# A change to a kernel

A Trainium2 kernel in raw Bass for eight cores. Each change is traced through the code before it is run; then its result is given, and at the end why.

## The inputs

From the reference program:

~~~python
kernel_name = 'mk_prb_d1_jaxref_4096_4121f2'
def setup_inputs(seed: int = 0):
    np.random.seed(seed)
    _w = jnp.asarray
    def _L0_attn_setup():
        import jax, jax.numpy as jnp
        import numpy as np
        EMB = 4096
        HEADS = 32
        SCALE = 4
        D = EMB // HEADS
        HKV = HEADS // SCALE
        B, S = (2, 2048)
        key = jax.random.key(seed)
        ks = jax.random.split(key, 7)
        std = 0.02
        return {'x': jax.random.normal(ks[0], (B, S, EMB), jnp.float32), 'Wq': jax.random.normal(ks[1], (EMB, D, HEADS), jnp.float32) * std, 'bq': jnp.zeros((D, HEADS), jnp.float32), 'Wk': jax.random.normal(ks[2], (EMB, D, HKV), jnp.float32) * std, 'bk': jnp.zeros((D, HKV), jnp.float32), 'Wv': jax.random.normal(ks[3], (EMB, D, HKV), jnp.float32) * std, 'bv': jnp.zeros((D, HKV), jnp.float32)}
    _L0_attn_in = _L0_attn_setup()
    def _L0_ffn_setup():
        import jax, jax.numpy as jnp
        import numpy as np
        LORA_RANK = 16
        LORA_ALPHA = 16
        LORA_SCALE = LORA_ALPHA / LORA_RANK
        key = jax.random.key(seed)
        k1, k2, k3, k4, k5 = jax.random.split(key, 5)
        B, S, D_IN, D_OUT, N_LORA, R = (8, 2048, 4096, 4096, 3, LORA_RANK)
        std = 1.0 / np.sqrt(D_IN)
        x = jax.random.normal(k1, (B, S, D_IN), dtype=jnp.float32)
        weight = jax.random.truncated_normal(k2, -3.0, 3.0, (D_OUT, D_IN), dtype=jnp.float32) * std
        bias = jax.random.normal(k3, (D_OUT,), dtype=jnp.float32) * 0.01
        lora_A = jax.random.normal(k4, (N_LORA, R, D_IN), dtype=jnp.float32) * std
        lora_B = jax.random.normal(k5, (N_LORA, D_OUT, R), dtype=jnp.float32) * 0.02
        lora_start_indices = jnp.arange(4, dtype=jnp.int64) * 2
        return {'x': x, 'weight': weight, 'bias': bias, 'lora_A': lora_A, 'lora_B': lora_B, 'lora_start_indices': lora_start_indices}
    _L0_ffn_in = _L0_ffn_setup()
    _d = {
        "L0_attn_x": _L0_attn_in["x"],
        "L0_attn_Wq": _L0_attn_in["Wq"],
        "L0_attn_bq": _L0_attn_in["bq"],
        "L0_attn_Wk": _L0_attn_in["Wk"],
        "L0_attn_bk": _L0_attn_in["bk"],
        "L0_attn_Wv": _L0_attn_in["Wv"],
        "L0_attn_bv": _L0_attn_in["bv"],
        "L0_ffn_weight": _L0_ffn_in["weight"],
        "L0_ffn_bias": _L0_ffn_in["bias"],
        "L0_ffn_lora_A": _L0_ffn_in["lora_A"],
        "L0_ffn_lora_B": _L0_ffn_in["lora_B"],
        "L0_ffn_lora_start_indices": _L0_ffn_in["lora_start_indices"],
    }
    _x0 = _d["L0_attn_x"]
    _d["L0_attn_x"] = jax.random.normal(jax.random.fold_in(jax.random.key(seed), 1), (2, 4096, 4096), dtype=_x0.dtype)
    del _x0
    return _d
~~~

## The kernel

This version passes the check below. Parts that the changes do not touch are left out, as marked.

~~~python
from contextlib import ExitStack
import numpy as np
import concourse.bass as bass
import concourse.mybir as mybir
from concourse.bass_utils import run_bass_kernel_spmd
F32 = mybir.dt.float32
BF16 = mybir.dt.bfloat16
I32 = mybir.dt.int32
AF = mybir.ActivationFunctionType
ALU = mybir.AluOpType
AX = mybir.AxisListType.X
P = 128
TPC = 1024
NT = 8
CH = 32
NH = 32
NB = 64
# ... lines 18 to 27 stand in the diff
    at_step = []
# ... lines 29 to 35 stand in the diff
        step_of += [n] * (upto - done)
        for u in range(done, upto):
            if n >= ready_from[u % 2]:
# ... lines 39 to 44 stand in the diff
    xr_d = nc.dram_tensor("xr", [64, P, 512], F32, kind="ExternalInput").ap()
    wall = nc.dram_tensor("wall", [48, P, 4096], F32, kind="ExternalInput").ap()
    wq_d = nc.dram_tensor("wq", [64, P, 2048], F32, kind="ExternalInput").ap()
    bk_d = nc.dram_tensor("bk", [P, 1024], F32, kind="ExternalInput").ap()
    bq_d = nc.dram_tensor("bq", [P, 32], F32, kind="ExternalInput").ap()
    bv_d = nc.dram_tensor("bv", [P, 8], F32, kind="ExternalInput").ap()
    fb_d = nc.dram_tensor("fb", [P, 32], F32, kind="ExternalInput").ap()
    ah_d = nc.dram_tensor("ah", [P, CH * 64], F32, kind="ExternalInput").ap()
# ... lines 53 to 55 left out
    cst_d = nc.dram_tensor("cst", [P, 40], F32, kind="ExternalInput").ap()
    id_d = nc.dram_tensor("ident", [P, P], F32, kind="ExternalInput").ap()
    out_d = nc.dram_tensor("out", [64, P, 512], F32, kind="ExternalOutput").ap()
    scr_q = nc.dram_tensor("scr_q", [TPC, 8, P], BF16, kind="Internal").ap()
    scr_k = nc.dram_tensor("scr_k", [TPC, 8, P], BF16, kind="Internal").ap()
    scr_b = nc.dram_tensor("scr_b", [8, P], F32, kind="Internal").ap()
    top = {"at": (nc.sbuf_base + 31) // 32 * 32}
    def put(name, cols, dt, at):
        return nc.alloc_sbuf_tensor_at(name, [P, cols], dt, offset=at)
    def region(size):
        at = top["at"]
# ... lines 67 to 69 left out
    xnT = put("xnT", CH * TPC, BF16, region(65536))
    ring_at = region(65536)
    ring = [put(f"w{i}", 4096, BF16, ring_at + 8192 * i) for i in range(8)]
    v_at = region(18432)
    vall = put("vall", TPC * 9, BF16, v_at)
# ... lines 75 to 77 left out
    xaT = put("xaT", TPC, BF16, region(2048))
    cst = put("cst_sb", 40, F32, region(160))
    maskM = put("maskM", 32, BF16, region(64))
    ident = put("ident_sb", P, BF16, region(256))
    ones = put("ones", P, BF16, region(256))
    bv = put("bv_sb", 8, F32, region(32))
    bq = put("bq_sb", 32, F32, region(128))
    bqs = put("bqs", 8, F32, region(32))
    fb = put("fb_sb", 32, F32, region(128))
    hm = put("hm", 1, F32, region(32))
# ... lines 88 to 98 left out
    mTs = put("mTs", P, BF16, region(256))
    rden = [put(f"rden{i}", 16, F32, region(64)) for i in range(2)]
    lo_at = region(16384)
# ... lines 102 to 107 stand in the diff
    xt = [put("xt0", 4096, F32, stage_at), put("xt1", 4096, F32, stage_at + 16384),
          put("xt2", 4096, F32, v_at)]
    xn = [put("xn0", 4096, BF16, ring_at + 8192 * 6), put("xn1", 4096, BF16, ring_at + 8192 * 7)]
    qpl = [put(f"qpl{i}", 512, BF16, stage_at + 1024 * i) for i in range(2)]
    kpl = [put(f"kpl{i}", 512, BF16, stage_at + 2048 + 1024 * i) for i in range(2)]
    qp2 = [put(f"qp2{i}", 512, BF16, stage_at + 4096 + 1024 * i) for i in range(2)]
# ... lines 114 to 119 stand in the diff
    with ctx:
        def sem(name):
            return ctx.enter_context(nc.semaphore(name))
        sc = ctx.enter_context(nc.psum_tensor("sc", [P, 2048], F32))
        hi = [ctx.enter_context(nc.psum_tensor(f"pb{i}", [P, 512], F32)) for i in range(4, 8)]
        def bank(i):
            return sc[:, 512 * i:512 * (i + 1)] if i < 4 else hi[i - 4][:]
        s_xl = [sem(f"xl{i}") for i in range(3)]
        s_xr = [sem(f"xr{i}") for i in range(3)]
        s_w = [sem(f"wl{i}") for i in range(8)]
# ... lines 130 to 139 stand in the diff
        s_nmr = sem("nmr")
        s_nD = sem("nD")
        s_sel = sem("sel")
# ... lines 143 to 151 stand in the diff
        s_rden = sem("rden")
        s_att = sem("att")
        s_fev = sem("fev")
        s_add = sem("add")
        s_ln, s_rstd = sem("ln"), sem("rstd")
# ... lines 157 to 162 stand in the diff
        s_kq = sem("kq")
        s_xa = sem("xa")
        s_v = sem("v")
        s_fu = sem("fu")
        s_S, s_ST, s_AV, s_mt = sem("S"), sem("ST"), sem("AV"), sem("mt")
# ... lines 168 to 173 stand in the diff
            for tt in range(NT):
                if tt >= 3:
                    sy.wait_ge(s_nD, tt - 2)
                sy.dma_start(out=xt[tt % 3][:, 0:2048],
                             in_=x_in[tt * P:(tt + 1) * P, 0:2048]).then_inc(s_xl[tt % 3], 16)
            for q in range(64):
                if q == 0:
                    sy.wait_ge(s_nD, 7)
                    sy.wait_ge(s_nA, 7)
                elif q == 2:
                    sy.wait_ge(s_nD, 8)
                    sy.wait_ge(s_nA, 8)
                elif q >= 4:
                    sy.wait_ge(s_qsum, q - 3)
                sy.dma_start(out=stage[q % 4][:], in_=wq_d[q]).then_inc(s_sg[q % 4], 16)
            def unit_turn(u):
# ... lines 190 to 237 stand in the diff
            for s in range(4):
                g.dma_start(out=ring[s][:], in_=wall[s]).then_inc(s_w[s], 16)
            g.wait_ge(s_xl[0], 48)
            g.wait_ge(s_xr[0], 48)
            g.dma_start(out=ring[4][:], in_=wall[4]).then_inc(s_w[4], 16)
            g.wait_ge(s_xl[1], 48)
            g.wait_ge(s_xr[1], 48)
            g.dma_start(out=ring[5][:], in_=wall[5]).then_inc(s_w[5], 16)
            for s in range(2, 4):
                g.wait_ge(s_tr, 32)
                g.dma_start(out=ring[4 + s][:], in_=wall[4 + s]).then_inc(s_w[4 + s], 16)
            for j in range(8):
                if j < 3:
                    g.wait_ge(s_pw, j + 1)
                else:
                    g.wait_ge(s_v, 2 * (j - 2))
                g.dma_start(out=ring[j % 3][:], in_=wall[8 + j]).then_inc(s_w[j % 3], 16)
                if j == 2:
                    g.dma_start(out=aall[:], in_=ah_d).then_inc(s_ab, 16)
                    g.dma_start(out=brow[0:64, :], in_=bh_d).then_inc(s_ab, 16)
                    g.dma_start(out=brow[64:128, :], in_=bh_d).then_inc(s_ab, 16)
            def add_attention(group, lo, hi):
                j, half = group[0] // 8, group[0] % 2
                g.wait_ge(s_att, hi // 16)
                for u in group:
                    g.wait_ge(s_js[u % NBUF], 16 * (u // NBUF + 1))
                dst = out_d.rearrange("(h x) p t -> x p h t", x=2)[half][:, group[0] // 2:group[-1] // 2 + 1,
                                                                        lo - 512 * half:hi - 512 * half]
                src = att[:, j * TPC + lo:j * TPC + hi].unsqueeze(1).broadcast_to([P, len(group), hi - lo])
# ... lines 267 to 285 stand in the diff
        def _(t):
            t.wait_ge(s_id, 16)
            def transposes(tt):
                t.wait_ge(s_nD, tt + 1)
                t.wait_ge(s_nA, tt + 1)
                for k in range(4):
                    if tt >= 1:
                        t.wait_ge(s_tev, 4 * (tt - 1) + k + 1)
                    dst = bank(k).bitcast(BF16)
# ... lines 295 to 298 left out
            def first_keys(tt, s):
                if s == 0 and tt >= 4:
                    t.wait_ge(s_kqev, tt - 3)
# ... lines 302 to 304 left out
                for c in range(8):
                    cc = 8 * s + c
                    mm = t.matmul(bank(4 + tt % 4), xnT[:, cc * TPC + tt * P:cc * TPC + (tt + 1) * P],
# ... lines 308 to 322 left out
            for s in range(4):
                t.wait_ge(s_w[4 + s], 16)
                for tt in range(NT):
                    if s == 0 and tt < 4:
                        t.wait_ge(s_tev, 32)
                    elif s == 0:
                        t.wait_ge(s_kqev, tt + 1)
                    for c in range(8):
                        cc = 8 * s + c
                        mm = t.matmul(bank(tt), xnT[:, cc * TPC + tt * P:cc * TPC + (tt + 1) * P],
                                      ring[4 + s][:, c * 512:(c + 1) * 512], start=(cc == 0), stop=(cc == 31))
                    if s == 3:
# ... lines 335 to 364 stand in the diff
                if i == 0:
                    if half == 0:
# ... lines 367 to 374 stand in the diff
                             start=(i == 0), stop=False)
                else:
                    if u == 0:
# ... lines 378 to 419 stand in the diff
                    nxt = next(ff, None)
                    if nxt is not None:
                        ff_matmul(*nxt)
            feed(G0)
            t.wait_ge(s_const, 3)
            for n in range(STEPS):
                if n < NB:
                    hh, i = n // 4, n % 4
                    if i == 0:
                        t.wait_ge(s_ql[hh % 2], 16 * (hh // 2 + 1))
# ... lines 430 to 436 stand in the diff
                        t.wait_ge(s_max, n)
                    for g in range(4):
                        rows = slice(32 * g, 32 * g + 32)
                        t.matmul(bank(g), qpl[hh % 2][rows, i * P:(i + 1) * P],
                                 kblk[hh % 2][rows, i * 512:(i + 1) * 512], start=True, stop=True).then_inc(s_S, 1)
                feed(G1)
                if n % 8 == 7 and n < NB:
                    t.wait_ge(s_max, n + 1)
                    if n >= LAG + 3:
                        t.wait_ge(s_att, n - LAG - 2)
                    t.transpose(bank(4 + n % 2).bitcast(BF16)[:, 512:512 + P], mbuf[(n // 8) % 2][:],
                                ident[:]).then_inc(s_mt, 1)
                b = n - LAG
                if 0 <= b < NB:
                    hh, i = b // 4, b % 4
                    if i == 0:
                        t.wait_ge(s_k2[hh % 2], 16 * (hh // 2 + 1))
# ... lines 454 to 459 left out
                    for g in range(4):
                        rows = slice(32 * g, 32 * g + 32)
                        t.matmul(bank(g), kp2[hh % 2][rows, i * P:(i + 1) * P],
                                 qblk[hh % 2][rows, i * 512:(i + 1) * 512], start=True, stop=False)
                    for g in range(4):
                        rows = slice(32 * g, 32 * g + 32)
# ... lines 466 to 468 left out
                if 0 <= b < NB:
# ... lines 470 to 474 left out
                    for a in range(16):
                        tok = 16 * b + a
                        av = t.matmul(bank(4 + b % 2)[:, 9 * a:9 * a + 9], ex[b % 2][:, a * P:(a + 1) * P],
                                      vall[:, tok * 9:tok * 9 + 9], start=True, stop=True)
                    av.then_inc(s_AV, 1)
                feed(G2)
            feed(33 * 64)
        @block.scalar
        def _(a):
            for tt in range(3):
# ... lines 485 to 495 stand in the diff
                                .rearrange("(s p) j d -> p s (j d)", s=2),
                                in_=qkv[e % 4][:].rearrange("p (s w) -> p s w", s=2)).then_inc(s_qkst[e % 4], 16)
            for tt in range(NT):
# ... lines 499 to 501 left out
                a.activation(lnv[:], mv[tt % 2][:, 1:2], AF.Ln, bias=epsc[:, 0:1]).then_inc(s_ln, 1)
                a.wait_ge(s_ln, tt + 1)
                if tt >= 2:
                    a.wait_ge(s_nD, tt - 1)
                a.activation(rst[tt % 2][:, 0:1], lnv[:], AF.Exp, scale=-0.5).then_inc(s_rstd, 1)
# ... lines 507 to 510 left out
                a.activation(xn[tt % 2][:, 2048:4096], xt[tt % 3][:, 2048:4096], AF.Identity,
                             bias=rst[tt % 2][:, 1:2], scale=rst[tt % 2][:, 0:1]).then_inc(s_nA, 1)
                if tt + 3 < NT:
# ... lines 514 to 516 left out
                    if tt == 0:
# ... lines 518 to 522 left out
                        a.dma_start(out=lsi[:], in_=lsi_d).then_inc(s_small, 16)
                        a.dma_start(out=bsel[:], in_=bsel_d).then_inc(s_small, 16)
                for k in range(4):
                    a.wait_ge(s_tr, 4 * tt + k + 1)
                    a.activation(xnT[:].rearrange("p (c t) -> p c t", t=TPC)[:, 8 * k:8 * k + 8, tt * P:(tt + 1) * P],
                                 bank(k).bitcast(BF16).rearrange("p (c t) -> p c t", t=P),
                                 AF.Copy).then_inc(s_tev, 1)
# ... lines 530 to 533 left out
                if tt == 3:
                    kq_store(0)
                if tt >= 3:
                    kq_store(tt - 2)
            a.wait_ge(s_bqst, 16)
# ... lines 539 to 610 stand in the diff
                    if c == 4:
                        v.wait_ge(s_xr[tt % 3], 16 * (tt // 3 + 1))
                    st = v.bn_stats(bst[tt % 2][:, 6 * c:6 * c + 6], xt[tt % 3][:, 512 * c:512 * (c + 1)])
# ... lines 614 to 619 left out
                v.scalar_tensor_tensor(rst[tt % 2][:, 1:2], mv[tt % 2][:, 0:1], -1.0, rst[tt % 2][:, 0:1],
                                       ALU.mult, ALU.mult).then_inc(s_nmr, 1)
# ... lines 622 to 624 left out
                v.tensor_scalar(xn[tt % 2][:, 0:2048], xt[tt % 3][:, 0:2048], rst[tt % 2][:, 0:1],
                                rst[tt % 2][:, 1:2], ALU.mult, ALU.add).then_inc(s_nD, 1)
                if tt == 4:
                    v.wait_ge(s_small, 96)
                    v.reduce_sum(bqs[:], bq[:].rearrange("p (j r) -> p j r", r=4), axis=AX).then_inc(s_bqs, 1)
                    v.tensor_copy(maskM[:], cst[:, 4:36]).then_inc(s_const, 1)
                    v.tensor_copy(lsif[:], lsi[:]).then_inc(s_sel, 1)
                    v.wait_ge(s_sel, 1)
                    v.tensor_scalar(cle[:], lsif[:], bsel[:, 0:1], None, ALU.is_le).then_inc(s_sel, 1)
                    v.wait_ge(s_sel, 2)
                    v.reduce_sum(nle[:], cle[:], axis=AX).then_inc(s_sel, 1)
# ... lines 636 to 646 stand in the diff
                v.wait_ge(s_sg[q % 4], 16 * (q // 4 + 1))
                v.tensor_tensor(stage[q % 4][:, 0:1024], stage[q % 4][:, 0:1024], stage[q % 4][:, 1024:2048],
                                ALU.add).then_inc(s_qpair, 1)
            def q_sum(q):
# ... lines 651 to 653 left out
                elif q < 32 and c == 0:
                    v.wait_ge(s_kq, 16)
                elif c == 0:
                    v.wait_ge(s_kq, 20 if s < 2 else 24)
                v.wait_ge(s_qpair, q + 1)
                v.tensor_tensor(ring[4 + s][:, c * 512:(c + 1) * 512], stage[q % 4][:, 0:512],
                                stage[q % 4][:, 512:1024], ALU.add).then_inc(s_qsum, 1)
            def q_weights(lo, hi):
                q_pair(lo)
                for q in range(lo, hi):
# ... lines 664 to 715 stand in the diff
                    v.wait_ge(s_S, 16 * (hh - 1))
                out = kblk[hh % 2][:].rearrange("p (i u e) -> p i u e", i=4, u=4)
                src = kpl[hh % 2][:].rearrange("p (i e) -> p i e", i=4)
                for u in range(4):
                    kb = v.tensor_scalar(out[:, :, u, :], src, cst[:, u:u + 1], None, ALU.mult)
                kb.then_inc(s_kB, 1)
            def q_block(hh):
                v.wait_ge(s_q2[hh % 2], 16 * (hh // 2 + 1))
                if hh >= 2:
                    v.wait_ge(s_ST, 16 * (hh - 1))
                out = qblk[hh % 2][:].rearrange("p (i u d) -> p i u d", i=4, u=4)
                src = qp2[hh % 2][:].rearrange("p (i d) -> p i d", i=4)
                for u in range(4):
                    qb = v.tensor_scalar(out[:, :, u, :], src, cst[:, u:u + 1], None, ALU.mult)
                qb.then_inc(s_qB, 1)
            def m_block(hh):
                if hh >= 2:
# ... lines 733 to 745 stand in the diff
                    tile = n // 8
                    if n % 8 == 0 and tile >= 2:
                        v.wait_ge(s_mt, tile - 1)
                    v.wait_ge(s_S, 4 * (n + 1))
                    v.reduce_max(mbuf[tile % 2][:].rearrange("p (g i u) -> p i g u", g=4, i=8)[:, n % 8],
                                 sc[:].rearrange("p (g u e) -> p g u e", g=4, u=4), axis=AX).then_inc(s_max, 1)
                    if n % 8 == 7:
                        v.wait_ge(s_mt, tile + 1)
                        v.tensor_copy(mTs[:], bank(4 + n % 2).bitcast(BF16)[:, 512:512 + P]).then_inc(s_mTs, 1)
# ... lines 755 to 773 left out
def _host_layout(inputs):
# ... lines 775 to 784 left out
    la = f32("L0_ffn_lora_A").reshape(48, CH, P).transpose(2, 1, 0)
    ah = np.zeros((P, CH, 64), np.float32)
# ... lines 787 to 791 left out
    cst = np.zeros((P, 40), np.float32)
    for u in range(4):
# ... lines 794 to 799 stand in the diff
        "wall": wall,
        "wq": np.ascontiguousarray(wqr),
        "bk": np.ascontiguousarray(np.broadcast_to(bk, (P, 1024))),
        "bq": np.ascontiguousarray(f32("L0_attn_bq").reshape(P, 32)),
        "bv": np.ascontiguousarray(f32("L0_attn_bv").reshape(P, 8)),
        "fb": np.ascontiguousarray(f32("L0_ffn_bias").reshape(P, 32)),
        "ah": np.ascontiguousarray(ah.reshape(P, CH * 64)),
        "bh": bh,
        "lsi": np.ascontiguousarray(np.broadcast_to(lsi, (P, 4))),
        "cst": cst,
# ... lines 810 to 829 left out
~~~

## The check

Each version is built for the chip and then run in the instruction-level simulator with its race detector on. The run must end, and the outputs must be finite and agree with the reference within bounds. A version can fail by a data race, a semaphore race, a deadlock, NaN or inf, wrong values, a read of memory that it has not written, or a refusal by the build. The simulator fills memory that was never written with NaN and refuses most reads of bytes that still belong to an earlier tile.

## Change 1, to the kernel above

~~~diff
--- before.py
+++ after.py
@@ -18,10 +18,13 @@
 LAG = 9
 STEPS = NB + LAG + 1
 NPRE = 6
-G0, G1, G2 = 44, 12, 9
+G0, G1, G2 = 88, 13, 8
 NBUF = 4
 VB = (0, 6)
 QB = 2
+XB = 0
+NQ = 64
+NSTREAM = 7 * 64 + 64 + 66 * NPRE
 QSCALE = float(np.float32(1.0) / np.float32(np.sqrt(np.float32(128.0))))
 EPS = 1e-5
 def step_plan():
@@ -29,7 +32,8 @@
     ready_from = [31 + LAG + 2, 63 + LAG + 2]
     late_from = [64, 65]
     step_of = [-1] * (2 * NPRE)
-    done = 2 * NPRE
+    done = 2 * NPRE + G0 // 33
+    step_of += [0] * (G0 // 33)
     for n in range(STEPS + 1):
         upto = min(64, 2 * NPRE + (G0 + n * (G1 + G2) + G1) // 33) if n < STEPS else 64
         at_step.append(list(range(done, upto)))
@@ -39,6 +43,10 @@
                 late_from[u % 2] = min(late_from[u % 2], u)
         done = upto
     return at_step, late_from, step_of
+def fed(q):
+    return (q * NSTREAM) // NQ
+def loads(u):
+    return len([w for w in range(2 * NPRE, u + 1) if w % NBUF == u % NBUF])
 def build():
     nc = bass.Bass("TRN2", target_bir_lowering=False)
     x_in = nc.dram_tensor("x_in", [TPC, 4096], F32, kind="ExternalInput").ap()
@@ -102,6 +110,8 @@
     aall = put("aall", CH * 64, BF16, lo_at)
     bkb = put("bkb", 1024, F32, lo_at + 4096)
     bqb = put("bqb", 1024, F32, lo_at + 8192)
+    bqt = put("bqt", 1024, BF16, lo_at + 4096)
+    bq3 = put("bq3", 1024, BF16, lo_at + 6144)
     qkv = [put(f"qkev{i}", 512, BF16, lo_at + 12288 + 1024 * i) for i in range(4)]
     ex = [put(f"ex{i}", 2048, BF16, lo_at + 4096 * i) for i in range(2)]
     mblk = [put(f"mblk{i}", 2048, BF16, lo_at + 8192 + 4096 * i) for i in range(2)]
@@ -114,6 +124,7 @@
     kp2 = [put(f"kp2{i}", 512, BF16, stage_at + 6144 + 1024 * i) for i in range(2)]
     kblk = [put(f"kblk{i}", 2048, BF16, stage_at + 8192 + 4096 * i) for i in range(2)]
     qblk = [put(f"qblk{i}", 2048, BF16, stage_at + 16384 + 4096 * i) for i in range(2)]
+    qk1 = [put(f"k1ev{i}", 512, BF16, ring_at + 8192 * 3 + 1024 * i) for i in range(8)]
     att = put("att", 8 * TPC, F32, ring_at + 8192 * 4)
     jb = [put(f"jb{i}", 512, F32, ring_at + 8192 * 3 + 2048 * i) for i in range(NBUF)]
     ctx = ExitStack()
@@ -130,10 +141,12 @@
         s_sg = [sem(f"sg{i}") for i in range(4)]
         s_id, s_small, s_bk, s_bqst, s_bqb, s_ab = [sem(x) for x in ("id", "small", "bkl", "bqst", "bql", "ab")]
         s_qkst = [sem(f"qkst{i}") for i in range(4)]
+        s_k1st = sem("k1st")
         s_ql, s_kl, s_q2, s_k2 = [[sem(f"{x}{i}") for i in range(2)] for x in ("ql", "kl", "q2l", "k2l")]
         s_jl = [sem(f"jl{i}") for i in range(NBUF)]
         s_js = [sem(f"js{i}") for i in range(NBUF)]
         s_acc = sem("acc")
+        s_xacc = sem("xacc")
         s_bst = sem("bst")
         s_mv = sem("mv")
         s_eps = sem("eps")
@@ -143,9 +156,9 @@
         s_bqs = sem("bqs")
         s_const = sem("const")
         s_kqev = sem("kqev")
+        s_bq3 = sem("bq3")
         s_qpair = sem("qpair")
         s_qsum = sem("qsum")
-        s_xaev = sem("xaev")
         s_kB, s_qB, s_M = sem("kB"), sem("qB"), sem("M")
         s_max = sem("max")
         s_mTs = sem("mTs")
@@ -157,6 +170,9 @@
         s_nA = sem("nA")
         s_tev = sem("tev")
         s_vev = sem("vev")
+        s_qev = sem("qev")
+        s_xaev = sem("xaev")
+        s_eev = sem("eev")
         s_exp = sem("exp")
         s_tr = sem("tr")
         s_pw = sem("pw")
@@ -168,6 +184,8 @@
         at_step, late_from, step_of = step_plan()
         late = [u >= late_from[u % 2] for u in range(64)]
         adds = [sum(late[:u + 1]) for u in range(64)]
+        def fev(u):
+            return u - 2 * NPRE + 1
         block = ctx.enter_context(nc.Block())
         @block.sync
         def _(sy):
@@ -190,48 +208,22 @@
                 if late[u]:
                     sy.wait_ge(s_add, adds[u])
                 else:
-                    sy.wait_ge(s_fev, u + 1)
+                    sy.wait_ge(s_fev, fev(u))
                 sy.dma_start(out=out_d[u], in_=jb[u % NBUF][:]).then_inc(s_js[u % NBUF], 16)
                 w = u + NBUF - 1
                 if NBUF <= w < 64:
                     sy.wait_ge(s_js[w % NBUF], 16 * (w // NBUF))
                     sy.dma_start(out=jb[w % NBUF][:], in_=xr_d[w]).then_inc(s_jl[w % NBUF], 16)
-            def s_side(hh):
-                sy.wait_ge(s_qkst[hh // 4], 128)
-                sy.wait_ge(s_qkst[hh // 2 % 4], 64)
-                if hh == 0:
-                    sy.wait_ge(s_qsum, 64)
-                if hh >= 2:
-                    sy.wait_ge(s_S, 16 * (hh - 1))
-                    sy.wait_ge(s_kB, hh - 1)
-                rows = slice(64 * hh, 64 * hh + 64)
-                sy.dma_start(out=kpl[hh % 2][:].rearrange("p (i d) -> p i d", i=4),
-                             in_=scr_k[rows].rearrange("(i a) j d -> (a j) i d", i=4)).then_inc(s_kl[hh % 2], 16)
-                sy.dma_start(out=qpl[hh % 2][:].rearrange("p (i d) -> p i d", i=4),
-                             in_=scr_q[rows].rearrange("(i a) j d -> (a j) i d", i=4)).then_inc(s_ql[hh % 2], 16)
-            def st_side(hh):
-                if hh >= 2:
-                    sy.wait_ge(s_ST, 16 * (hh - 1))
-                    sy.wait_ge(s_qB, hh - 1)
-                rows = slice(64 * hh, 64 * hh + 64)
-                sy.dma_start(out=qp2[hh % 2][:].rearrange("p (i d) -> p i d", i=4),
-                             in_=scr_q[rows].rearrange("(i a) j d -> (a j) i d", i=4)).then_inc(s_q2[hh % 2], 16)
-                sy.dma_start(out=kp2[hh % 2][:].rearrange("p (i d) -> p i d", i=4),
-                             in_=scr_k[rows].rearrange("(i a) j d -> (a j) i d", i=4)).then_inc(s_k2[hh % 2], 16)
-            s_side(0)
-            s_side(1)
-            st_side(0)
-            for n, mine in enumerate(at_step):
-                if n % 4 == 0 and 2 <= n // 4 + 1 < 16:
-                    s_side(n // 4 + 1)
-                if (n - LAG + 4) % 4 == 0 and 1 <= (n - LAG + 4) // 4 < 16:
-                    st_side((n - LAG + 4) // 4)
+            for u in range(2 * NPRE, at_step[0][0]):
+                unit_turn(u)
+            for mine in at_step:
                 for u in mine:
                     unit_turn(u)
             for i in range(NBUF):
                 sy.wait_ge(s_js[i], 16 * (64 // NBUF))
             parts = [{u // 8 for u in range(half, 64, 2) if not late[u]} for half in range(2)]
-            sy.wait_ge(s_acc, 16 * (len(parts[0]) + 3 * len(parts[1])))
+            sy.wait_ge(s_acc, 16 * (len(parts[0]) + 2 * len(parts[1])))
+            sy.wait_ge(s_xacc, 16 * (2 * NPRE // 4))
         @block.gpsimd
         def _(g):
             g.dma_start(out=ident[:], in_=id_d).then_inc(s_id, 16)
@@ -267,19 +259,34 @@
                 g.dma_start(out=dst, in_=src, accum_op=ALU.add).then_inc(s_acc, 16)
             groups = [[[u for u in range(8 * j + half, 8 * j + 8, 2) if not late[u]] for j in range(8)]
                       for half in range(2)]
+            def add_residuals(k):
+                for i in range(NBUF):
+                    g.wait_ge(s_js[i], 16 * (k + 1))
+                g.dma_start(out=out_d[4 * k:4 * k + 4].rearrange("u p t -> p u t"),
+                            in_=xr_d[4 * k:4 * k + 4].rearrange("u p t -> p u t"),
+                            accum_op=ALU.add).then_inc(s_xacc, 16)
             adds_due = [(44, grp, 0, 512) for grp in groups[0] if grp]
-            for due, lo, hi in ((60, 512, 768), (68, 768, 896), (STEPS, 896, TPC)):
+            for due, lo, hi in ((60, 512, 768), (STEPS, 768, TPC)):
                 adds_due += [(due, grp, lo, hi) for grp in groups[1] if grp]
+            residuals = list(range(2 * NPRE // 4))
             for h in range(NH):
                 m = 8 + h
                 if h < 3:
                     g.wait_ge(s_v, 2 * (6 + h))
                 else:
                     g.wait_ge(s_fu, 2 * (h - 2))
+                if h == NPRE + 1:
+                    g.wait_ge(s_qsum, NQ)
                 g.dma_start(out=ring[m % 3][:], in_=wall[16 + h]).then_inc(s_w[m % 3], 16)
-                for _ in range(2 if h >= 3 else 0):
-                    if adds_due and step_of[2 * h - 5] >= adds_due[0][0]:
-                        add_attention(*adds_due.pop(0)[1:])
+                now = step_of[2 * h - 5] if h >= 3 else -1
+                if now >= 0 and residuals:
+                    add_residuals(residuals.pop(0))
+                room = 2048
+                while adds_due and now >= adds_due[0][0] and room > 0:
+                    due, grp, lo, hi = adds_due.pop(0)
+                    g.wait_ge(s_xacc, 16 * (2 * NPRE // 4))
+                    add_attention(grp, lo, hi)
+                    room -= len(grp) * (hi - lo)
             for due, grp, lo, hi in adds_due:
                 add_attention(grp, lo, hi)
         @block.tensor
@@ -335,30 +342,31 @@
                         mm.then_inc(s_kq, 1)
                     elif tt == NT - 1:
                         mm.then_inc(s_pw, 1)
-            def adapters():
-                t.wait_ge(s_ab, 48)
-                for c in range(CH):
-                    lo = 64 * (c % 2)
-                    for half in range(2):
-                        if c == 0:
-                            t.wait_ge(s_kqev, 13 + half)
-                        mm = t.matmul(bank(4 + half)[lo:lo + 64, :], aall[:, c * 64:(c + 1) * 64],
-                                      xnT[:, c * TPC + half * 512:c * TPC + (half + 1) * 512],
-                                      start=(c < 2), stop=(c >= 30))
-                mm.then_inc(s_xa, 1)
-            def value_head(j):
-                t.wait_ge(s_w[j % 3], 16 * (2 + j // 3))
-                for half in range(2):
-                    b = VB[j % 2] + half
+            def value_matmul(j, half, c):
+                b = VB[j % 2] + half
+                if c == 0:
+                    if half == 0:
+                        t.wait_ge(s_w[j % 3], 16 * (2 + j // 3))
                     if j < 2:
                         t.wait_ge(s_kqev, 9 + b)
                     else:
                         t.wait_ge(s_vev, 2 * (j - 2) + half + 1)
-                    for c in range(CH):
-                        mm = t.matmul(bank(b), ring[j % 3][:, c * P:(c + 1) * P],
-                                      xnT[:, c * TPC + half * 512:c * TPC + (half + 1) * 512],
-                                      start=(c == 0), stop=(c == CH - 1))
+                mm = t.matmul(bank(b), ring[j % 3][:, c * P:(c + 1) * P],
+                              xnT[:, c * TPC + half * 512:c * TPC + (half + 1) * 512],
+                              start=(c == 0), stop=(c == CH - 1))
+                if c == CH - 1:
                     mm.then_inc(s_v, 1)
+            def adapter_matmul(c, half):
+                if c == 0 and half == 0:
+                    t.wait_ge(s_ab, 48)
+                if c == 0:
+                    t.wait_ge(s_vev, 12 + half + 1)
+                lo = 64 * (c % 2)
+                mm = t.matmul(bank(XB + half)[lo:lo + 64, :], aall[:, c * 64:(c + 1) * 64],
+                              xnT[:, c * TPC + half * 512:c * TPC + (half + 1) * 512],
+                              start=(c < 2), stop=(c >= 30))
+                if c == CH - 1 and half == 1:
+                    mm.then_inc(s_xa, 1)
             def ff_matmul(u, i):
                 h, half = u // 2, u % 2
                 slot = (8 + h) % 3
@@ -367,8 +375,10 @@
                         t.wait_ge(s_w[slot], 16 * (2 + (8 + h) // 3))
                     if u < 2:
                         t.wait_ge(s_vev, 15 + u)
+                    elif u - 2 < 2 * NPRE:
+                        t.wait_ge(s_eev, u - 1)
                     else:
-                        t.wait_ge(s_fev, u - 1)
+                        t.wait_ge(s_fev, fev(u - 2))
                 if i < CH:
                     t.matmul(bank(6 + half), ring[slot][:, i * P:(i + 1) * P],
                              xnT[:, i * TPC + half * 512:i * TPC + (half + 1) * 512],
@@ -378,42 +388,45 @@
                         t.wait_ge(s_xaev, 2)
                     t.matmul(bank(6 + half), brow[:, h * P:(h + 1) * P],
                              xaT[:, half * 512:(half + 1) * 512], start=False, stop=True).then_inc(s_fu, 1)
-            def query_pair(sb):
-                for pr in range(4):
-                    if sb == 0 and pr < 2:
-                        t.wait_ge(s_kqev, 11 + pr)
-                    elif sb == 0:
-                        t.wait_ge(s_xaev, pr - 1)
+            def query_matmuls(q):
+                sb, k = q // 16, q % 16
+                if k == 0:
+                    t.wait_ge(s_bq3, 4)
+                    for pr in range(4):
+                        if sb == 0:
+                            t.wait_ge(s_kqev, 11 + pr)
+                        else:
+                            t.wait_ge(s_qev, 4 * (sb - 1) + pr + 1)
+                        t.matmul(bank(QB + pr), ones[0:3, :],
+                                 bq3[0:3, sb * 256:(sb + 1) * 256].unsqueeze(1).broadcast_to([3, 2, 256]),
+                                 start=True, stop=False)
+                t.wait_ge(s_qsum, q + 1)
+                for half in range(2):
+                    c = 2 * k + half
+                    at = (k % 8) * 512 + half * 256
+                    for tt in range(NT):
+                        pr, side = tt // 2, tt % 2
+                        mm = t.matmul(bank(QB + pr)[:, side * 256:side * 256 + 256],
+                                      xnT[:, c * TPC + tt * P:c * TPC + (tt + 1) * P],
+                                      ring[4 + 2 * (sb % 2) + k // 8][:, at:at + 256],
+                                      start=False, stop=(c == CH - 1 and side == 1))
+                        if c == CH - 1 and side == 1:
+                            mm.then_inc(s_kq, 1)
+            for half in range(2):
+                for c in range(CH):
+                    value_matmul(0, half, c)
+            values = [(j, half, c) for j in range(1, 8) for half in range(2) for c in range(CH)]
+            inner = [(c, half) for c in range(CH) for half in range(2)]
+            early = [(u, i) for u in range(2 * NPRE) for i in range(33)]
+            for q in range(NQ):
+                query_matmuls(q)
+                for m in range(fed(q), fed(q + 1)):
+                    if m < 448:
+                        value_matmul(*values[m])
+                    elif m < 512:
+                        adapter_matmul(*inner[m - 448])
                     else:
-                        t.wait_ge(s_kqev, 16 + 4 * (sb - 1) + pr + 1)
-                    for side in range(2):
-                        tt = 2 * pr + side
-                        for c in range(CH):
-                            if tt == 0 and c % 16 == 0:
-                                t.wait_ge(s_qsum, 16 * sb + 8 * (c // 16 + 1))
-                            at = (c // 2 % 8) * 512 + (c % 2) * 256
-                            mm = t.matmul(bank(QB + pr)[:, side * 256:side * 256 + 256],
-                                          xnT[:, c * TPC + tt * P:c * TPC + (tt + 1) * P],
-                                          ring[4 + 2 * (sb % 2) + c // 16][:, at:at + 256],
-                                          start=(c == 0), stop=(c == CH - 1))
-                    mm.then_inc(s_kq, 1)
-            def early_units(lo, hi):
-                for u in range(lo, hi):
-                    for i in range(33):
-                        ff_matmul(u, i)
-            for j in range(4):
-                value_head(j)
-            adapters()
-            query_pair(0)
-            value_head(4)
-            value_head(5)
-            query_pair(1)
-            value_head(6)
-            value_head(7)
-            early_units(0, 6)
-            query_pair(2)
-            early_units(6, 2 * NPRE)
-            query_pair(3)
+                        ff_matmul(*early[m - 512])
             ff = iter([(u, i) for u in range(2 * NPRE, 64) for i in range(33)])
             def feed(count):
                 for _ in range(count):
@@ -430,7 +443,7 @@
                         t.wait_ge(s_kB, hh + 1)
                     if n == 0:
                         t.wait_ge(s_vev, 16)
-                        t.wait_ge(s_kqev, 32)
+                        t.wait_ge(s_qev, 16)
                     elif n > LAG:
                         t.wait_ge(s_exp, n - LAG)
                     else:
@@ -485,11 +498,15 @@
                 a.dma_start(out=xt[tt][:, 2048:4096],
                             in_=x_in[tt * P:(tt + 1) * P, 2048:4096]).then_inc(s_xr[tt], 16)
             def kq_store(e):
-                a.wait_ge(s_kqev, e + 1)
+                if e < 16:
+                    a.wait_ge(s_kqev, e + 1)
+                else:
+                    a.wait_ge(s_qev, e - 15)
                 if e < 16:
                     tt, b = e % 8, e // 8
+                    src, done = (qkv[e % 4], s_qkst[e % 4]) if e < 8 else (qk1[tt], s_k1st)
                     a.dma_start(out=scr_k[tt * P:(tt + 1) * P, 4 * b:4 * b + 4, :],
-                                in_=qkv[e % 4][:].rearrange("p (j d) -> p j d", j=4)).then_inc(s_qkst[e % 4], 16)
+                                in_=src[:].rearrange("p (j d) -> p j d", j=4)).then_inc(done, 16)
                 else:
                     pr, sb = e % 4, (e - 16) // 4
                     a.dma_start(out=scr_q[pr * 256:(pr + 1) * 256, 2 * sb:2 * sb + 2, :]
@@ -539,72 +556,125 @@
             a.dma_start(out=bqb[:], in_=scr_b.rearrange("j d -> (j d)").partition_broadcast(P)).then_inc(s_bqb, 16)
             for e in range(6, 16):
                 kq_store(e)
-            a.wait_ge(s_kq, 8)
-            for k in range(4):
-                a.dma_start(out=jb[k][:], in_=xr_d[k]).then_inc(s_jl[k], 16)
-            def value_evac(j):
+            def value_evac(j, half):
+                if j == 0 and half == 0:
+                    a.wait_ge(s_nD, 6)
+                    a.wait_ge(s_small, 96)
+                a.wait_ge(s_v, 2 * j + half + 1)
+                dst = vall[:, half * 512 * 9:(half + 1) * 512 * 9].rearrange("p (t n) -> p t n", n=9)[:, :, j]
+                a.activation(dst, bank(VB[j % 2] + half), AF.Identity,
+                             bias=bv[:, j:j + 1]).then_inc(s_vev, 1)
+            def adapter_evac():
+                a.wait_ge(s_sel, 4)
+                a.wait_ge(s_xa, 1)
                 for half in range(2):
-                    if j == 0 and half == 0:
-                        a.wait_ge(s_nD, 6)
-                        a.wait_ge(s_small, 96)
-                    a.wait_ge(s_v, 2 * j + half + 1)
-                    dst = vall[:, half * 512 * 9:(half + 1) * 512 * 9].rearrange("p (t n) -> p t n", n=9)[:, :, j]
-                    a.activation(dst, bank(VB[j % 2] + half), AF.Identity,
-                                 bias=bv[:, j:j + 1]).then_inc(s_vev, 1)
-            for j in range(4):
-                value_evac(j)
-            for e in range(16, 20):
-                kq_store(e)
-            value_evac(4)
-            value_evac(5)
-            for e in range(20, 24):
-                kq_store(e)
-            value_evac(6)
-            value_evac(7)
-            def early_turn(u):
-                a.wait_ge(s_fev, u + 1)
+                    a.activation(xaT[:, half * 512:(half + 1) * 512], bank(XB + half), AF.Identity,
+                                 scale=hm[:, 0:1]).then_inc(s_xaev, 1)
+            def early_unit(u):
+                h, half = u // 2, u % 2
+                a.wait_ge(s_fu, u + 1)
+                if u < NBUF:
+                    a.wait_ge(s_k1st, 128)
+                else:
+                    a.wait_ge(s_js[u % NBUF], 16 * (u // NBUF))
+                a.activation(jb[u % NBUF][:], bank(6 + half), AF.Identity, bias=fb[:, h:h + 1]).then_inc(s_eev, 1)
+                a.wait_ge(s_eev, u + 1)
                 a.dma_start(out=out_d[u], in_=jb[u % NBUF][:]).then_inc(s_js[u % NBUF], 16)
                 w = u + NBUF - 1
-                if w >= NBUF:
+                if w >= 2 * NPRE:
                     a.wait_ge(s_js[w % NBUF], 16 * (w // NBUF))
                     a.dma_start(out=jb[w % NBUF][:], in_=xr_d[w]).then_inc(s_jl[w % NBUF], 16)
-            for u in range(6):
-                early_turn(u)
-            for e in range(24, 28):
+            def query_evac(e):
+                a.wait_ge(s_qkst[e % 4], 16 * (e // 4 - 2))
+                a.wait_ge(s_kq, e + 1)
+                a.activation(qkv[e % 4][:], bank(QB + e % 4), AF.Copy).then_inc(s_qev, 1)
+            value_evac(0, 0)
+            value_evac(0, 1)
+            ends = [(32 * k + 32, k) for k in range(14)] + [(512, 14)]
+            ends += [(512 + 33 * (u + 1), 15 + u) for u in range(2 * NPRE)]
+            stored = sb = 0
+            for end, k in ends:
+                if sb < 3 and fed(16 * sb + 15) < end:
+                    for e in range(16 + 4 * sb, 20 + 4 * sb):
+                        query_evac(e)
+                    sb += 1
+                if k < 14:
+                    value_evac(1 + k // 2, k % 2)
+                elif k == 14:
+                    adapter_evac()
+                else:
+                    early_unit(k - 15)
+                if stored < sb:
+                    for e in range(16 + 4 * stored, 20 + 4 * stored):
+                        kq_store(e)
+                    stored += 1
+            for e in range(28, 32):
+                query_evac(e)
                 kq_store(e)
-            for u in range(6, 2 * NPRE):
-                early_turn(u)
-            for e in range(28, 32):
-                kq_store(e)
+            def s_side(hh):
+                a.wait_ge(s_qkst[hh // 4], 96)
+                a.wait_ge(s_qkst[hh // 2 % 4], 32)
+                a.wait_ge(s_k1st, 128)
+                if hh == 0:
+                    a.wait_ge(s_qsum, NQ)
+                if hh >= 2:
+                    a.wait_ge(s_S, 16 * (hh - 1))
+                    a.wait_ge(s_kB, hh - 1)
+                rows = slice(64 * hh, 64 * hh + 64)
+                a.dma_start(out=kpl[hh % 2][:].rearrange("p (i d) -> p i d", i=4),
+                            in_=scr_k[rows].rearrange("(i a) j d -> (a j) i d", i=4)).then_inc(s_kl[hh % 2], 16)
+                a.dma_start(out=qpl[hh % 2][:].rearrange("p (i d) -> p i d", i=4),
+                            in_=scr_q[rows].rearrange("(i a) j d -> (a j) i d", i=4)).then_inc(s_ql[hh % 2], 16)
+            def st_side(hh):
+                if hh >= 2:
+                    a.wait_ge(s_ST, 16 * (hh - 1))
+                    a.wait_ge(s_qB, hh - 1)
+                rows = slice(64 * hh, 64 * hh + 64)
+                a.dma_start(out=qp2[hh % 2][:].rearrange("p (i d) -> p i d", i=4),
+                            in_=scr_q[rows].rearrange("(i a) j d -> (a j) i d", i=4)).then_inc(s_q2[hh % 2], 16)
+                a.dma_start(out=kp2[hh % 2][:].rearrange("p (i d) -> p i d", i=4),
+                            in_=scr_k[rows].rearrange("(i a) j d -> (a j) i d", i=4)).then_inc(s_k2[hh % 2], 16)
+            s_side(0)
+            s_side(1)
+            st_side(0)
+            s_side(2)
+            s_side(3)
             for b in range(NB):
                 a.wait_ge(s_ST, 4 * (b + 1))
-                if b == 0:
-                    a.wait_ge(s_kqev, 32)
                 if b >= 2:
                     a.wait_ge(s_AV, b - 1)
                 a.activation(ex[b % 2][:], sc[:], AF.Exp, scale=QSCALE).then_inc(s_exp, 1)
+                if b % 4 == 3 and (b + 13) // 4 < 16:
+                    s_side((b + 13) // 4)
+                if b % 4 == 0 and (b + 4) // 4 < 16:
+                    st_side((b + 4) // 4)
         @block.vector
         def _(v):
             v.memset(epsc[:], EPS).then_inc(s_eps, 1)
             v.memset(ones[:], 1.0).then_inc(s_const, 1)
-            def kq_evac(e):
+            def key_evac(e):
                 tt, b = e % 8, e // 8
-                src = bank(4 + tt % 4 if e < 8 else tt if e < 16 else QB + e % 4)
+                src, dst = (bank(4 + tt % 4), qkv[tt % 4]) if b == 0 else (bank(tt), qk1[tt])
                 if e == 0:
                     v.wait_ge(s_bk, 16)
-                if e == 16:
-                    v.wait_ge(s_bqb, 16)
-                if e >= 4:
-                    v.wait_ge(s_qkst[e % 4], 16 * (e // 4))
+                if 4 <= e < 8:
+                    v.wait_ge(s_qkst[e % 4], 16)
+                elif e == 8:
+                    v.wait_ge(s_kq, 8)
                 v.wait_ge(s_kq, e + 1)
-                if e < 16:
-                    v.tensor_tensor(qkv[e % 4][:], src, bkb[:, b * 512:(b + 1) * 512], ALU.add).then_inc(s_kqev, 1)
-                else:
-                    sb = (e - 16) // 4
-                    v.tensor_tensor(qkv[e % 4][:].rearrange("p (s w) -> p s w", s=2),
-                                    src.rearrange("p (s w) -> p s w", s=2),
-                                    bqb[:, sb * 256:(sb + 1) * 256].unsqueeze(1).broadcast_to([P, 2, 256]),
-                                    ALU.add).then_inc(s_kqev, 1)
+                v.tensor_tensor(dst[:], src, bkb[:, b * 512:(b + 1) * 512], ALU.add).then_inc(s_kqev, 1)
+            def split_query_biases():
+                v.wait_ge(s_bqb, 16)
+                v.wait_ge(s_kqev, 16)
+                v.tensor_copy(bqt[0:3, :], bqb[0:3, :]).then_inc(s_bq3, 1)
+                v.wait_ge(s_bq3, 1)
+                v.scalar_tensor_tensor(bqb[0:3, :], bqt[0:3, :], cst[0:3, 37:38], bqb[0:3, :],
+                                       ALU.mult, ALU.add).then_inc(s_bq3, 1)
+                v.wait_ge(s_bq3, 2)
+                v.tensor_copy(bqt[0:3, :], bqb[0:3, :]).then_inc(s_bq3, 1)
+                v.wait_ge(s_bq3, 3)
+                v.scalar_tensor_tensor(bq3[0:3, :], bqt[0:3, :], cst[0:3, 38:39], bqb[0:3, :],
+                                       ALU.mult, ALU.add).then_inc(s_bq3, 1)
             for tt in range(NT):
                 v.wait_ge(s_xl[tt % 3], 16 * (tt // 3 + 1))
                 for c in range(8):
@@ -636,11 +706,11 @@
                     v.wait_ge(s_sel, 3)
                     v.tensor_scalar(hm[:], cst[:, 36:37], nle[:, 0:1], None, ALU.is_equal).then_inc(s_sel, 1)
                 if tt == 3:
-                    kq_evac(0)
+                    key_evac(0)
                 if tt >= 3:
-                    kq_evac(tt - 2)
-            kq_evac(6)
-            kq_evac(7)
+                    key_evac(tt - 2)
+            key_evac(6)
+            key_evac(7)
             v.wait_ge(s_nA, 6)
             v.memset(vall[:].rearrange("p (t n) -> p t n", n=9)[:, :, 8], 1.0).then_inc(s_const, 1)
             def q_pair(q):
@@ -664,52 +734,27 @@
                     if q + 1 < hi:
                         q_pair(q + 1)
                     q_sum(q)
-            def xa_evac():
-                v.wait_ge(s_sel, 4)
-                v.wait_ge(s_xa, 1)
-                for half in range(2):
-                    v.tensor_scalar(xaT[:, half * 512:(half + 1) * 512], bank(4 + half), hm[:, 0:1], None,
-                                    ALU.mult).then_inc(s_xaev, 1)
             def unit(u):
                 h, half = u // 2, u % 2
                 v.wait_ge(s_fu, u + 1)
-                v.wait_ge(s_jl[u % NBUF], 16 * (u // NBUF + 1))
+                v.wait_ge(s_jl[u % NBUF], 16 * loads(u))
                 v.scalar_tensor_tensor(jb[u % NBUF][:], bank(6 + half), fb[:, h:h + 1], jb[u % NBUF][:],
                                        ALU.add, ALU.add).then_inc(s_fev, 1)
                 if late[u]:
-                    v.wait_ge(s_fev, u + 1)
+                    v.wait_ge(s_fev, fev(u))
                     v.wait_ge(s_att, 32 * (half + 1))
                     j = h // 4
                     v.tensor_tensor(jb[u % NBUF][:], jb[u % NBUF][:],
                                     att[:, j * TPC + half * 512:j * TPC + (half + 1) * 512],
                                     ALU.add).then_inc(s_add, 1)
-            q_weights(0, 6)
+            q_weights(0, 4)
             for e in range(8, 12):
-                kq_evac(e)
-            q_weights(6, 7)
+                key_evac(e)
+            q_weights(4, 5)
             for e in range(12, 16):
-                kq_evac(e)
-            q_weights(7, 19)
-            xa_evac()
-            at = 19
-            for e, to in ((16, 21), (17, 22), (18, 24), (19, 26), (20, 33), (21, 34), (22, 35), (23, 36)):
-                q_weights(at, to)
-                at = to
-                kq_evac(e)
-            for u, to in enumerate((42, 43, 45, 46, 47, 48)):
-                q_weights(at, to)
-                at = to
-                unit(u)
-            for e, to in ((24, 49), (25, 50), (26, 51), (27, 52)):
-                q_weights(at, to)
-                at = to
-                kq_evac(e)
-            for u in range(6, 2 * NPRE):
-                q_weights(at, at + 2)
-                at += 2
-                unit(u)
-            for e in range(28, 32):
-                kq_evac(e)
+                key_evac(e)
+            split_query_biases()
+            q_weights(5, NQ)
             def k_block(hh):
                 v.wait_ge(s_kl[hh % 2], 16 * (hh // 2 + 1))
                 if hh >= 2:
@@ -733,13 +778,15 @@
                     v.wait_ge(s_ST, 16 * (hh - 1))
                 if hh < 2:
                     for i in range(4):
-                        v.wait_ge(s_qkst[i], 128)
+                        v.wait_ge(s_qkst[i], 96)
                 v.wait_ge(s_mTs, hh // 2 + 1)
                 off = 16 * (hh % 2)
                 v.tensor_tensor(mblk[hh % 2][:].rearrange("p (w d) -> p w d", d=P),
                                 mTs[:].unsqueeze(1).broadcast_to([P, 16, P]),
                                 maskM[:, off:off + 16].unsqueeze(2).broadcast_to([P, 16, P]),
                                 ALU.mult).then_inc(s_M, 1)
+            for u in range(2 * NPRE, at_step[0][0]):
+                unit(u)
             k_block(0)
             for n, mine in enumerate(at_step):
                 if n < NB:
@@ -794,6 +841,8 @@
         cst[:, u] = (p // 8) % 4 == u
     for w in range(32):
         cst[:, 4 + w] = -1.0 * (p % 32 == w)
+    cst[1:3, 37] = -1.0
+    cst[2, 38] = -1.0
     cst[:, 36] = np.where(p % 64 < 48, (p % 64) // 16 + 2, -1)
     lsi = np.asarray(inputs["L0_ffn_lora_start_indices"], np.int32).reshape(1, 4)
     return {
~~~

### Trace

1. Hunks in order.
- Constants: `G0, G1, G2` become 88, 13, 8; `XB`, `NQ`, `NSTREAM` are new.
- `step_plan` starts at `done` = 14; `fed` and `loads` are new.
- SBUF: `bqt` and `bq3` lie over `bkb`; `qk1` lies over ring[3] and `jb`.
- Semaphores: `s_k1st`, `s_xacc`, `s_bq3`, `s_qev`, `s_eev`; `s_fev` now counts from unit 12.
- Sync loses `s_side`/`st_side` to scalar; gpsimd gains `add_residuals` and a `s_qsum` wait.
- Tensor: queries run chunk by chunk, biases enter by a K=3 matmul, and values, adapter (banks 0, 1) and early units interleave.
- Scalar evacuates queries, adapter and early units; vector keeps keys and splits the bias.
- Host: `cst` columns 37 and 38.

2. Stream counts. `NSTREAM` = 448 + 64 + 396 = 908. `values` has 7·64 = 448 items, `inner` 64, `early` 396; `fed(64)` = 908, so every item issues once.

3. Bias split. All rows of `bqb` hold b. Column 37 is 0, -1, -1, so the rows become b, b-hi, b-hi. `bqt` then holds hi, mid, mid. Column 38 is 0, 0, -1, giving bf16 rows hi, mid, lo. Each op waits on `s_bq3` for its predecessor, as the Trainium skill's DRAIN warning on the Vector engine requires. `bkb` lies at lo_at+4096..8192, the same bytes as `bqt` and `bq3`; `v.wait_ge(s_kqev, 16)` places the split after its last read. `cst` was awaited at tt == 4. The values hold.

4. Query accumulation. Does `start=True` on the bias lose a half? It covers 512 columns (2×256), so the whole bank gets its bits; later matmuls use `start=False` and add. The Trainium skill's PSUM page says bits are cleared per bank and quadrant by the first matmul, and nothing restarts the bank mid-group. Stop comes on c == 31, side 1, the bank's last matmul. `ones` is written by vector's second instruction, well before `s_bq3` reaches 4.

5. Query banks 2..5. The first pass waits `s_kqev` 11..14, the evacuations of keys from banks 2..5. Pass sb waits `s_qev` 4(sb-1)+pr+1, the matching scalar read. Each q reads `ring[4 + 2*(sb%2) + k//8]` after `s_qsum` q+1. Vector overwrites at q = 32 after `s_kq` 20 and at q = 48 after 24; four increments per sb make these the ends of sb 0 and sb 1.

6. Banks 0, 1, 6, 7. Values j = 0, 1 wait `s_kqev` 9, 10, 15, 16. The adapter waits `s_vev` 13 and 14, which are j = 6 in banks 0 and 1. Units 0 and 1 wait `s_vev` 15 and 16. The scores at n = 0 overwrite banks 0 and 1 after the adapter's read, because `ff_matmul` at i = 32 has already waited `s_xaev` 2.

7. Can scalar and tensor block each other? `fed(15)` = 212, so scalar runs queries 16..19 before end 224. `fed(31)` = 439: before end 448. `fed(47)` = 666: before end 677 (unit 4). In each case the event's last matmul is issued after the query chunk. At q = 16 tensor needs `s_qev` 1..4, already ahead on scalar. Between 212 and 227 the new group at item 224 (j = 4, half 1) needs `s_vev` 6, from end 128. At q = 48, items reach 680; unit 5 begins at 677 and needs `s_eev` 4, ahead of the evacuation. Queries 28..31 follow unit 11, with nothing waiting on them earlier than n = 0.

8. Staging `qkv`. Totals per slot are 2 key stores and 4 query stores: 96. `query_evac` 16 waits 32, and 28 waits 80. `m_block` and `s_side` use 96. The eight `qk1` stores give 128 on `s_k1st`, awaited only in full. `key_evac(8)` waits `s_kq` 8, so ring[3]'s first-key reads are finished.

9. `jb` and counts. Unit 0 writes after `s_k1st` 128; unit 4 waits `s_js` 16. Scalar at u = 9, 10, 11 loads 12, 13, 14 after 48. `loads(12)` = 1 matches the single load into slot 0. Sync loads 15 at turn 12. `fev(12)` = 1; `s_eev` 11 and 12 guard units 12 and 13.

10. `feed(88)` issues units 12, 13 and 22 matmuls of 14. `at_step[0]` starts at 14 and is nonempty since (88+13)//33 = 3. Vector runs 12 and 13 before `k_block(0)`, so unit 14's wait on `s_fev` 1 is met. Its weights h = 7 wait `s_qsum` 64 on gpsimd, which needs only queries of sb 1; early units need h ≤ 5. No cycle appears.

11. Moved sides. `s_side(3)` waits `s_S` 32 and `s_kB` 2 before any exp. Tensor reaches n = 7 without exp, whose gate starts at n > 9. Then `s_side(4)` follows b = 3, that is n = 12, and `st_side(1)` follows b = 0, n = 9: the steps at which sync issued them. They now sit behind an exp, so could vector ask too early? Its calls after `reduce_max` are in left-out lines. `st_side(2)` after b = 4 needs ST 16, met by b = 3. Removing scalar's `s_kqev` 32 wait leaves `ex` over `aall` and `bq3` only, whose matmuls precede `s_ST`.

12. Residual adds. `s_js` 16(k+1) on all four slots means units 4k..4k+3 are stored. They run at h = 9, 10, 11. `add_attention` waits `s_xacc` 48, so two accumulates never overlap on the same bytes, the hazard the Trainium skill's DMA page names. Sync's final counts match: one add for each even group, two for each odd, plus 48.

13. Operands. `hm` as scalar-engine scale, a step-0 moving operand and three-partition vector ops all start in quadrant 0. The flat output against a [3, 2, 256] operand has equal element counts; the builder's shape check is not printed.

14. No fault was followed to its end. The riskiest new access is scalar's delayed query reads of banks 2..5 against tensor's next bias start; `t.wait_ge(s_qev, 4 * (sb - 1) + pr + 1)` closes it. The residual doubt is a cycle through the unseen vector placement. The forecast is a pass.

Verdict before the run: it passes the check (chance of passing: 77 in 100).

### Result

The version passed the check.

## Why change 1 passed

A near version deadlocked:

~~~text
DeadlockException: Deadlock detected!
simulate(): machine quiescent with 5 timeline(s) still parked — deadlock:
  Core 0: DVE waits for PE, PE waits for DVE.
  Core 0: DVE is stuck at I-8955 (EventSemaphore, just before kernel.py:792): S (Sem183) is 0 and must be >= 4. PE I-3841 (Matmult, kernel.py:450) would add 1, but comes 28 instructions after I-3813, where PE is stuck; 255 more instructions would add to it.
  Core 0: PE is stuck at I-3813 (EventSemaphore, just before kernel.py:380): fev (Sem166) is 0 and must be >= 1. DVE I-8959 (TensorScalarPtr, kernel.py:738) would add 1, but comes 4 instructions after I-8955, where DVE is stuck; 51 more instructions would add to it.
[cut]
~~~

From that version to this one:

~~~diff
--- before.py
+++ after.py
@@ -33,5 +33,6 @@
     late_from = [64, 65]
     step_of = [-1] * (2 * NPRE)
-    done = 2 * NPRE
+    done = 2 * NPRE + G0 // 33
+    step_of += [0] * (G0 // 33)
     for n in range(STEPS + 1):
         upto = min(64, 2 * NPRE + (G0 + n * (G1 + G2) + G1) // 33) if n < STEPS else 64
@@ -214,4 +215,6 @@
                     sy.wait_ge(s_js[w % NBUF], 16 * (w // NBUF))
                     sy.dma_start(out=jb[w % NBUF][:], in_=xr_d[w]).then_inc(s_jl[w % NBUF], 16)
+            for u in range(2 * NPRE, at_step[0][0]):
+                unit_turn(u)
             for mine in at_step:
                 for u in mine:
@@ -783,4 +786,6 @@
                                 maskM[:, off:off + 16].unsqueeze(2).broadcast_to([P, 16, P]),
                                 ALU.mult).then_inc(s_M, 1)
+            for u in range(2 * NPRE, at_step[0][0]):
+                unit(u)
             k_block(0)
             for n, mine in enumerate(at_step):
~~~

The change could most easily have broken at the feed before the score loop. `G0` is 88, so `feed(G0)` issues all 33 matmuls of units 12 and 13 and 22 of unit 14. Before its first matmul unit 14 waits `t.wait_ge(s_fev, fev(u - 2))`, which is `s_fev` ≥ 1, vector's result for unit 12. The score matmuls that raise `s_S` come after that feed on the same queue. Vector must therefore finish unit 12 before its first `v.wait_ge(s_S, 4 * (n + 1))`.

The lines that ensure it are `done = 2 * NPRE + G0 // 33` (14) and the loop `for u in range(2 * NPRE, at_step[0][0]): unit(u)` ahead of `k_block(0)`. The sync queue's matching loop stores the same two units and loads units 15 and 16.

The near version had none of these. Its `at_step[0]` began at 12, and vector reached the `s_S` wait first. The message shows that: DVE at S 0, needing 4; PE at fev 0, needing 1; the DVE instruction that would raise fev comes 4 after the stuck one.

The deciding rule comes from code and message: each engine's waits hold its later instructions. Data order is kept by `s_qev`, `s_eev`, `s_k1st` and `s_xacc`.

On a chip. No chip run of this version is shown, and a pass in the simulator leaves that open.

The trace in hindsight. The forecast was right. Step 10 decided it: 88 matmuls reach into unit 14, and "Vector runs 12 and 13 before `k_block(0)`".

Step 11 is false in "`ex` over `aall` and `bq3` only": `ex` spans lo_at to lo_at+8192, so `bqt` and `bkb` lie under it too. Their last uses precede `s_bq3` 4, so the conclusion stands.

Step 12 is false in "`add_attention` waits `s_xacc` 48": that wait stands in the `while` loop before the call. The trailing loop has none, but follows waited adds on the same queue.

Steps 5, 8 and 11 rested partly on left-out lines. The result settles step 13's shape check and step 14's doubt about a cycle, for the simulator.

To carry over. When a change enlarges the block of matmuls issued before a loop, count which units it reaches and check that the consumer engine frees their banks before it waits on a result the producer issues only after that block.
